# A change to a kernel

A Trainium2 kernel in raw Bass. Each change is traced through the code before it is run; then its result is given, and at the end why.

## The inputs

From the reference program:

~~~python
kernel_name = 'mk_adj_preln_d1_adj_256_b18c82'
_drawn_inputs = setup_inputs
def setup_inputs(seed: int = 0):
    np.random.seed(seed)
    _w = jnp.asarray
    def _rec_inputs():
        import jax
        import jax.numpy as jnp
        _gk = jax.random.key(seed)
        x = -0.000929 + 1 * jax.random.normal(jax.random.fold_in(_gk, 1), (8192, 256), jnp.float32)
        _w = (1.0 + jnp.arange(8192, dtype=jnp.float32)) ** -0.5
        _w = _w / _w.mean()
        _pij = jnp.clip(0.00195312 * _w[:, None] * _w[None, :], 0.0, 1.0)
        _a = jax.random.uniform(jax.random.fold_in(_gk, 2), (8192, 8192)) < _pij
        _a = jnp.logical_or(_a, jnp.eye(8192, dtype=bool))
        _af = _a.astype(jnp.float32)
        _af = _af * jax.random.uniform(jax.random.fold_in(_gk, 3), (8192, 8192), jnp.float32, 0.05, 1)
        adj = _af
        return x, adj
    x, adj = _rec_inputs()
    def _L0_gnn_setup():
        import jax, jax.numpy as jnp
        import numpy as np
        N = 4096
        IN = 256
        H = 8
        D = 32
        ALPHA = 0.2
        key = jax.random.key(seed)
        ks = jax.random.split(key, 9)
        xav = lambda k, sh: jax.random.normal(k, sh, jnp.float32) * np.float32(np.sqrt(2.0 / (sh[0] + sh[-1])))
        return {'x': jax.random.normal(ks[0], (N, IN), jnp.float32), 'adj_matrix': jax.random.uniform(ks[1], (N, N), jnp.float32), 'W': xav(ks[2], (H * D, IN)), 'We': xav(ks[3], (H, 1)), 'be': jnp.zeros((H,), jnp.float32), 'a_src': xav(ks[4], (H, D)), 'a_dst': xav(ks[5], (H, D)), 'Wr': xav(ks[6], (H * D, IN)), 'br': jnp.zeros((H * D,), jnp.float32)}
    _L0_gnn_all = _L0_gnn_setup()
    _L0_gnn_in = {k: v for k, v in _L0_gnn_all.items() if k in ('W', 'We', 'be', 'a_src', 'a_dst', 'Wr', 'br', )}
    del _L0_gnn_all
    return {
        "x": x,
        "adj": adj,
        "L0_gnn_W": _L0_gnn_in["W"],
        "L0_gnn_We": _L0_gnn_in["We"],
        "L0_gnn_be": _L0_gnn_in["be"],
        "L0_gnn_a_src": _L0_gnn_in["a_src"],
        "L0_gnn_a_dst": _L0_gnn_in["a_dst"],
        "L0_gnn_Wr": _L0_gnn_in["Wr"],
        "L0_gnn_br": _L0_gnn_in["br"],
    }
def setup_inputs(seed=0):
    import zlib
    import numpy as np
    out = dict(_drawn_inputs(seed))
    spreads = {'L0_gnn_be': (0.0, 2.0), 'L0_gnn_br': (0.0, 0.1)}
    factors = {'L0_gnn_We': 2.95, 'L0_gnn_a_src': 2.996}
    for name, (base, spread) in spreads.items():
        noise = np.random.default_rng([zlib.crc32(name.encode()), seed]).standard_normal(out[name].shape)
        drawn = base * np.exp(spread * noise) if base else spread * noise
        out[name] = jnp.asarray(drawn.astype(out[name].dtype))
    for name, factor in factors.items():
        out[name] = (out[name] * factor).astype(out[name].dtype)
    return out
~~~

## The kernel

This version passes the check below. Parts that the changes do not touch are left out, as marked.

~~~python
from contextlib import ExitStack
import numpy as np
import concourse.bass as bass
from concourse import mybir
ALU = mybir.AluOpType
ACT = mybir.ActivationFunctionType
F32 = mybir.dt.float32
U32 = mybir.dt.uint32
I32 = mybir.dt.int32
AX_X = mybir.AxisListType.X
P = 128
N = 8192
IN = 256
H = 8
D = 32
HD = H * D
TILES = N // P
UNITS = TILES // 2
ROW = HD + H
# ... lines 20 to 22 left out
PAD = 8
JBITS = 17
# ... lines 25 to 30 stand in the diff
HEAD = 9
WINDOWS = (((0, 8, 16),), ((8, 24, 8),), ((24, 48, 4), (48, 64, 2)), ((64, 128, 2),))
# ... lines 33 to 76 left out
KMAX = 8 * (KLIST // 8 + 1)
# ... lines 78 to 81 left out
OUTS = 6
# ... lines 83 to 87 left out
        self.c, self.t, self.K, self.group, self.place = c, t, group.K, group, place
# ... lines 89 to 103 left out
class Unit:
    def __init__(self, u, K, group, place):
        self.u, self.K, self.group, self.place = u, K, group, place
# ... lines 107 to 112 left out
        cuts = [n * i // self.parts for i in range(self.parts + 1)]
        return list(zip(cuts[:-1], cuts[1:]))
# ... lines 115 to 125 stand in the diff
        self.W, self.D = HEAD + 2 * ks[0], ks[0] + 1
        self.first, self.listed = first, first + self.n
def plan():
    sources, units, groups = [], [], []
# ... lines 130 to 132 left out
        for i, K in enumerate(ks):
# ... lines 134 to 139 left out
    for group in groups[1:]:
        group.ranked_at = min(u for u in range(len(units)) if found[u] >= group.listed)
        group.placed_at = group.ranked_at + 1
        group.dealt_after = min(max(group.placed_at + 1, group.first - 3), group.first - 1)
# ... lines 144 to 152 stand in the diff
            for k in range(lo, hi):
                owner[un.slot(k)] = ("part_sum", part_sums + n + 1)
        for k in range(un.K - un.act_slots, un.K):
# ... lines 156 to 162 stand in the diff
            done = units[un.u - LATE]
            done.store_seq = issued
            issued += 2 if done.partial else 1
        for group in groups[1:]:
# ... lines 167 to 172 left out
    for un in units[-LATE:]:
        un.store_seq = issued
# ... lines 175 to 181 left out
def gat_kernel(nc, x, adj, W, We, be, a_src, a_dst, Wr, br, out):
    table = nc.dram_tensor("table", (N + PAD, ROW), F32, kind="Internal").ap()
    resid = nc.dram_tensor("resid", (N, HD), F32, kind="Internal").ap()
# ... lines 185 to 188 left out
    with ExitStack() as ctx:
        sources, units, groups, found, issued = plan()
        lists = [nc.dram_tensor(f"lists{group.g}", (group.n * P, group.W), F32, kind="Internal").ap() for group in groups]
        def sb(name, shape, dt=F32):
            return ctx.enter_context(nc.sbuf_tensor(name, shape, dt))
        def sem(name):
# ... lines 195 to 212 stand in the diff
        seg_base = {(n, w): sb(f"seg_base{n}_{int(10 * w)}", [P, n * 8]) for n, w in sorted(set(SEGS.values()))}
        s_all = sb("s_all", [P, TILES, H])
        flags = sb("flags", [P, TILES])
        flagT = sb("flagT", [TILES, 1])
# ... lines 217 to 219 left out
        arena = sb("arena", [P, GSLOTS * ROW + 2 * sum(WIDES)])
# ... lines 221 to 249 left out
        lower = sb("lower", [P, P])
        pre = sb("pre", [P, 2, KMAX * H])
        flag8 = sb("flag8", [P, 1])
# ... lines 253 to 260 stand in the diff
        def part(width):
            at[0] += width
            return gflat[:, at[0] - width:at[0]]
        w_sb = part(2 * IN).rearrange("p (q n) -> p q n", q=2)
        wr_sb = part(2 * IN).rearrange("p (q n) -> p q n", q=2)
        a_blk = part(32).rearrange("p (q n) -> p q n", q=2)
        x_sb = part(4 * 2 * IN).rearrange("p (u b n) -> p u b n", u=4, b=2)
# ... lines 268 to 289 stand in the diff
        ushift = sb("ushift", [P, 2])
        uleak = sb("uleak", [P, 2])
        nmax = sb("nmax", [P, 2])
# ... lines 293 to 303 left out
        comb_w = comb_part(PARTS * H).rearrange("p (w h) -> p w h", w=PARTS)
        comb_max, comb_sum, comb_rec = (comb_part(H) for _ in range(3))
# ... lines 306 to 313 stand in the diff
            "comb_weight", "comb_scaled", "comb_done", "comb_out", "pad_out", "base_set",
# ... lines 315 to 324 left out
        def hold(eng, semaphore, value):
            eng.wait_ge(semaphore, value)
            eng.sem_inc(S["held"], 1)
# ... lines 328 to 348 left out
        def own_head(group):
            if group.t0 is None:
                return ids[:, 0:NV], window_scores[:, :, :], window_flags[:, :]
            rows = slice(group.t0, group.t0 + group.n)
# ... lines 353 to 361 left out
        by_unit = lambda a, u: a[bass.ts(u, 2 * P), :].rearrange("(b p) n -> p b n", p=P)
        block = ctx.enter_context(nc.Block())
        @block.sync
# ... lines 365 to 371 stand in the diff
            for q in range(2):
                for r in range(4):
                    h = 4 * q + r
                    for o, a in ((0, a_dst), (H, a_src)):
                        sp.dma_start(a_blk[D * r:D * r + D, q, o + h:o + h + 1],
# ... lines 377 to 383 stand in the diff
            sp.wait_ge(S["window_zero"], 2)
# ... lines 385 to 391 left out
            sp.wait_ge(S["s_done"], 1)
# ... lines 393 to 419 left out
            sp.sem_inc(S["d_u1"], 2)
# ... lines 421 to 423 left out
            def dense_tile(sp, t):
# ... lines 425 to 430 left out
                    sp.dma_start(dres[:, :], resid[bass.ts(t, P), :]).then_inc(S["d_res"], 16)
# ... lines 432 to 446 left out
        @block.gpsimd
# ... lines 448 to 453 stand in the diff
            pool.affine_select(out=ident[:, :], in_=ones[:, :], compare_op=ALU.is_equal, fill=0.0,
# ... lines 455 to 468 left out
            for group in groups:
# ... lines 470 to 473 left out
                for lo, hi in zip(edges[:-1], edges[1:]):
                    last = pool.memset(limits[:, group.g, lo:hi], float(room[lo]))
            last.then_inc(S["consts_set"], 1)
            pool.memset(pad_row[:, 0:HD], 0.0)
# ... lines 478 to 500 stand in the diff
                return S[f"landed{seq % LANES}"]
            def gather(un):
                rec = pairs(record(un), un.K).bitcast(U32)
# ... lines 504 to 509 stand in the diff
                            waited[summed] = value
                            pool.wait_ge(S[summed], value)
                    lane, n = turn(un.gather_seq + k), un.rows(k)
# ... lines 513 to 515 left out
            def store(un):
                pool.wait_ge(S["evac"], un.u + 1)
                lane = turn(un.store_seq)
                if un.partial:
                    row = bass.IndirectOffsetOnAxis(ap=record(un)[:, 0:1].bitcast(U32), axis=0)
                    pool.indirect_dma_start(
                        part_out[:, :], row, out_sb[un.u % OUTS], None).then_inc(lane, 16)
# ... lines 523 to 526 left out
                pool.indirect_dma_start(
                    out[:, :], bass.IndirectOffsetOnAxis(ap=record(un)[:, 0:1].bitcast(U32), axis=0),
                    out_sb[un.u % OUTS], None, compute_op=ALU.add).then_inc(lane, 16)
# ... lines 530 to 536 left out
            def load_dealt(group):
                landed(pool, group.deal_seq + group.n)
                if group.g >= HOMES:
                    before = groups[group.g - HOMES]
                    landed(pool, units[before.first + before.n - 1].store_seq + (2 if before.t0 is None else 1))
                    pool.wait_ge(S["pre_done"], before.first + before.n)
                lane = turn(group.load_seq)
                pool.dma_start(dealt[group.g % HOMES][:, 0:group.n * group.W].rearrange("p (n w) -> p n w", n=group.n),
# ... lines 545 to 550 stand in the diff
                    store(units[un.u - LATE])
                if un.u == comb_store_at:
                    pool.wait_ge(S["comb_done"], 1)
                    pool.dma_start(out[0:P, :], comb_out, accum_op=ALU.add).then_inc(S["comb_out"], 16)
# ... lines 555 to 563 left out
            pool.sem_inc(S["d_free"], 1)
        @block.vector
        def _(dve):
            v = nc.vector
            v.memset(adj_sb[:, 1, :], 0.0).then_inc(S["window_zero"], 1)
            def window_numbers():
# ... lines 570 to 581 left out
                v.tensor_reduce(window_no[:, 2:3], steps3[:, 0:5], AX_X, ALU.add).then_inc(S["window_step"], 1)
                dve.wait_ge(S["window_step"], 12)
                v.tensor_tensor(window_sq, window_no, window_no, ALU.mult).then_inc(S["window_step"], 1)
# ... lines 585 to 590 left out
                for k in range(NV):
                    v.tensor_scalar(window_base[k], window_base[k], window_no[:, k:k + 1], None, ALU.add
                                    ).then_inc(S["window_step"], 1)
                dve.wait_ge(S["window_step"], 17 + NV)
# ... lines 595 to 601 stand in the diff
                dve.wait_ge(S[f"x_in{q}"], 16 * (u // 4) + 16)
                for b in range(2):
                    last = v.bn_stats(stat[:, q, b, :], x_sb[:, q, b, :])
                last.then_inc(S["bn_done"], 1)
                dve.wait_ge(S["bn_done"], u + 1)
                for b in range(2):
# ... lines 608 to 630 stand in the diff
                b, bounds = so.buf, so.bounds
                a = adj_sb[:, b, so.col:so.col + bounds[-1]]
# ... lines 633 to 636 left out
                for s in range(first, end):
                    if so.t is None:
                        dve.wait_ge(S[f"window_in{c}"], 16 * sum(1 for _ in so.windows()))
# ... lines 640 to 650 left out
            def keys(c):
# ... lines 652 to 661 left out
                v.scalar_tensor_tensor(out=jpad[:, 0:VN], in0=val8[:, 0:VN], scalar=0.0, in1=jpad[:, 0:VN],
                                       op0=ALU.is_gt, op1=ALU.mult).then_inc(S["masked_keys"], 1)
# ... lines 664 to 673 left out
            def sort_step(c, m):
# ... lines 675 to 683 left out
                for keys_of, top, done in ((kl, sl, S["sorted_lo"]), (kh, sh, S["sorted_hi"])):
                    if m:
                        dve.wait_ge(done, sorted_before[c] + m - (c if done is S["sorted_lo"] else 0))
# ... lines 687 to 706 left out
            def count(group):
                g, n, K, D = group.g, group.n, group.K, group.D
                rec = stage[g % HOMES][:, 0:n * group.W].rearrange("p (n w) -> p n w", n=n)
                own_ids, own_s, _ = own_head(group)
                va = valid[:, 0:n * K].rearrange("p (n k) -> p n k", n=n)
                sv, av = (w[:, 0:n * D].rearrange("p (n d) -> p n d", n=n) for w in (same, above))
                dg = degree[:, 0:n].unsqueeze(2).to_broadcast([P, n, D])
                dv = numbers[:, 0:D].unsqueeze(1).to_broadcast([P, n, D])
                if group.t0 is None:
                    dve.wait_ge(S["own_in"], 16 * sum(1 for so in sources[:NV] for _ in so.windows()))
                v.tensor_copy(rec[:, :, 0].bitcast(U32), own_ids)
                v.tensor_copy(rec[:, :, 1:HEAD], own_s).then_inc(S["headed"], 1)
                dve.wait_ge(S["decoded"], group.listed)
                places = rec[:, :, HEAD:].bitcast(U32).rearrange("p n (k two) -> p n k two", two=2)[:, :, :, 0]
                v.tensor_scalar(va, places, 0.0, None, ALU.is_gt).then_inc(S["validated"], 1)
                dve.wait_ge(S["validated"], g + 1)
                v.tensor_reduce(degree[:, 0:n], va, AX_X, ALU.add).then_inc(S["counted"], 1)
                dve.wait_ge(S["counted"], g + 1)
                v.tensor_tensor(sv, dg, dv, ALU.is_equal)
                v.tensor_tensor(av, dg, dv, ALU.is_gt).then_inc(S["compared"], 1)
                dve.wait_ge(S["compared"], g + 1)
                v.tensor_reduce(above_sum[:, 0:D], above[:, 0:n * D].rearrange("p (n d) -> p d n", n=n), AX_X, ALU.add
                                ).then_inc(S["above_summed"], 1)
            def place(group):
                g, n, D = group.g, group.n, group.D
                own_flags = own_head(group)[2]
                sv, av, pv = (w[:, 0:n * D].rearrange("p (n d) -> p n d", n=n) for w in (same, above, ps_rank))
                dve.wait_ge(S["rank_ps"], g + 1)
                v.tensor_tensor(av, sv, pv, ALU.mult).then_inc(S["rank_picked"], 1)
                v.tensor_tensor(excess[:, 0:D], ps_above[:, 0:D], limits[:, g, 0:D], ALU.subtract).then_inc(S["over_a"], 1)
                dve.wait_ge(S["rank_picked"], g + 1)
                v.tensor_reduce(rank_f[:, 0:n], av, AX_X, ALU.add).then_inc(S["rank_added"], 1)
                dve.wait_ge(S["over_a"], g + 1)
                v.tensor_reduce(over[:, :], excess[:, 0:D], AX_X, ALU.max).then_inc(S["over_b"], 1)
                dve.wait_ge(S["rank_added"], g + 1)
                v.tensor_copy(rank[:, g % HOMES, 0:n], rank_f[:, 0:n]).then_inc(S["ranked"], 1)
                dve.wait_ge(S["over_b"], g + 1)
                dve.wait_ge(S["flag_b"], group.listed)
                v.tensor_tensor(own_flags, own_flags, over[:, 0:1].to_broadcast([P, n]), ALU.max
                                ).then_inc(S["over_c"], 1)
# ... lines 747 to 777 left out
            def evacuate(un):
                u = un.u
                dve.wait_ge(S["tile_sum"], u + 1)
# ... lines 781 to 786 stand in the diff
                v.tensor_tensor(out_sb[u % OUTS].rearrange("p (h d) -> p h d", d=D),
                                ps_sum[:, u % 2, 0:HD].rearrange("p (h d) -> p h d", d=D),
                                rinv[:, u % 2, :].unsqueeze(2).to_broadcast([P, H, D]), ALU.mult).then_inc(S["evac"], 1)
            def combine_clear():
                v.memset(adj_sb[:, 1, 0:PARTS * (HD + ML)], 0.0).then_inc(S["comb_clear"], 1)
                dve.wait_ge(S["comb_clear"], 1)
                v.memset(comb_ml[:, :, 0:H], NEG).then_inc(S["comb_clear"], 1)
            def combine_shift():
                dve.wait_ge(S["comb_in"], 16 * 2 * sum(len(rows) for rows in WINDOWS))
# ... lines 796 to 800 left out
            def combine_out():
                dve.wait_ge(S["comb_exp"], 1)
                v.tensor_tensor(comb_w, comb_w, comb_ml[:, :, H:ML], ALU.mult).then_inc(S["comb_mul"], 1)
                dve.wait_ge(S["comb_mul"], 1)
                v.tensor_reduce(comb_sum, comb_w.rearrange("p w h -> p h w"), AX_X, ALU.add).then_inc(S["comb_summed"], 1)
                dve.wait_ge(S["comb_summed"], 1)
                v.reciprocal(comb_rec, comb_sum).then_inc(S["comb_inv"], 1)
# ... lines 808 to 815 left out
                v.tensor_reduce(comb_out, comb.rearrange("p w n -> p n w"), AX_X, ALU.add).then_inc(S["comb_done"], 1)
# ... lines 817 to 832 left out
                    decode(c)
# ... lines 834 to 846 stand in the diff
            for un in units:
# ... lines 848 to 889 left out
            def dense_tile(dve, t):
                    n = dve.snap(done)
                    dve.wait_ge(S["d_adj"], n * 16 + 16)
                    v.tensor_scalar(bias_m, a_t, 0.0, NEG, ALU.is_le, ALU.mult).then_inc(S["d_mask"], 1)
                    hold(dve, S["d_mask"], n + 1)
                    def scores(g, h, b):
                        u = [u_sb[b][:, r * HALF:(r + 1) * HALF] for r in range(2)]
                        def leak(r):
                            v.scalar_tensor_tensor(out=u[r], in0=u[r], scalar=ALPHA, in1=u[r],
                                                   op0=ALU.mult, op1=ALU.max).then_inc(S["d_leak"], 1)
                        hold(dve, S["d_pv"], g + 1)
                        v.tensor_scalar(u[0], a_t[:, 0:HALF], we_all[:, bass.ds(h, 1)],
                                        s_all[:, bass.ds(t, 1), bass.ds(h, 1)].rearrange("p a h -> p (a h)"),
                                        ALU.mult, ALU.add).then_inc(S["d_own"], 1)
                        for r in range(2):
                            dve.wait_ge(S[f"d_dst{r}"], n * (16 * H) + (h * 16 + 16))
                            w = dst_bc[:, r * HALF:(r + 1) * HALF]
                            v.tensor_tensor(w, w, bias_m[:, r * HALF:(r + 1) * HALF], ALU.add).then_inc(S["d_w"], 1)
                        for r in range(2):
                            hold(dve, S["d_src"] if r else S["d_own"], g + 1)
                            hold(dve, S["d_w"], g * 2 + (r + 1))
                            v.tensor_tensor_reduce(u[r], u[r], dst_bc[:, r * HALF:(r + 1) * HALF], 1.0, -3e38,
                                                   ALU.add, ALU.max, umax[:, r:r + 1]).then_inc(S["d_u1"], 1)
# ... lines 913 to 924 left out
                    def finish(g, h, b):
# ... lines 926 to 929 left out
                        v.reciprocal(urec[:, b:b + 1], uden[:, b:b + 1]).then_inc(S["d_rec"], 1)
                        dve.wait_ge(S["d_rec"], g + 1)
                        dve.wait_ge(S["d_oT"], g + 1)
                        v.scalar_tensor_tensor(out=dout[:, bass.ts(h, D)], in0=ps_out[:, b, :],
                                               scalar=urec[:, b:b + 1], in1=dres[:, bass.ts(h, D)],
                                               op0=ALU.mult, op1=ALU.add).then_inc(S["d_fin"], 1)
# ... lines 936 to 950 left out
        def _(act):
            s = nc.scalar
            act.wait_ge(S["eps_set"], 1)
            def centre(u, q):
                act.wait_ge(S["nmean_done"], u + 1)
# ... lines 956 to 962 stand in the diff
            def turned(u, q):
                act.wait_ge(S["hnT_ps"], u + 1)
                s.activation(hnT[:, q % 2, :, :], ps_hnT[:, q % 2, :, :], ACT.Copy).then_inc(S["hnT_done"], 1)
            def copies(u, q):
                act.wait_ge(S["proj_done"], u + 1)
                if not isinstance(u, int) or u >= 2:
                    half = u // 2 if isinstance(u, int) else u >> 1
                    act.wait_ge(S[f"hd_out{q % 2}"], half * 16)
                    act.wait_ge(S["s_done"], u - 1)
# ... lines 972 to 978 stand in the diff
                deviation(u, u % 4)
# ... lines 980 to 982 left out
                    copies(u - 2, (u - 2) % 4)
# ... lines 984 to 989 stand in the diff
                listed(act, un)
# ... lines 991 to 993 left out
                for h in range(H):
                    last = s.activation(pv[:, h, :], pairs(rec, K)[:, :, 1], ACT.Identity,
                                        scale=we_all[:, h:h + 1], bias=rec[:, 1 + h:2 + h])
                last.then_inc(S["pre_all"], 1)
                act.wait_ge(S["pre_all"], un.u + 1)
                for i, tail in enumerate(un.tails):
                    if tail < K:
                        rows, cells = slice(P - P // 4 * (i + 1), P - P // 4 * i), slice(tail * H, K * H)
                        last = s.activation(pre[rows, b, cells], ones[rows, 0:1].to_broadcast([P // 4, (K - tail) * H]),
                                            ACT.Copy, scale=NEG)
                last.then_inc(S["pre_done"], 1) if un.tails[0] < K else act.sem_inc(S["pre_done"], 1)
            def exps(un):
# ... lines 1006 to 1012 left out
                for k in range(K - un.act_slots, K):
                    for h in range(H):
# ... lines 1015 to 1025 stand in the diff
            done = act.alloc_register("dense_act")
            act.reg_mov(done, 0)
            act.wait_ge(S["gr_ready"], 1)
            def dense_tile(act, t):
                    n = act.snap(done)
                    def edge_scores(g, h, b):
                        hold(act, S["d_pv"], g + 1)
                        half = slice(HALF, N)
                        s.activation(u_sb[b][:, half], a_t[:, half], ACT.Identity, scale=we_all[:, bass.ds(h, 1)],
                                     bias=s_all[:, bass.ds(t, 1), bass.ds(h, 1)].rearrange("p a h -> p (a h)")
# ... lines 1036 to 1042 left out
                    def sums_out(g, b):
                        act.wait_ge(S["d_acc"], g + 1)
                        s.activation(ot_sb[:, b, :], ps_acc[:, b, :], ACT.Copy).then_inc(S["d_ot"], 1)
                    def head(g, h, b, first=False, last=False):
# ... lines 1047 to 1049 left out
                        for q in range(16):
# ... lines 1051 to 1056 left out
                            s.activation(pt_sb[q % 4], ps_pt[q % 4], ACT.Copy).then_inc(S["d_ev"], 1)
# ... lines 1058 to 1069 left out
                    act.sem_inc(S["d_free"], 1)
# ... lines 1071 to 1073 left out
        def _(pe):
# ... lines 1075 to 1089 left out
            def turn(u, q):
                pe.wait_ge(S["hn_done"], u + 1)
                for b in range(2):
                    for c in range(2):
                        last = m.transpose(ps_hnT[:, q % 2, b, c * P:(c + 1) * P],
                                           hn[:, q % 2, b, c * P:(c + 1) * P], ident[:, :])
                last.then_inc(S["hnT_ps"], 1)
            def maps(u, q):
# ... lines 1098 to 1122 stand in the diff
                    pe.wait_ge(S["evac"], u - 1)
                for n, (lo, hi) in enumerate(un.dve_parts()):
# ... lines 1125 to 1135 left out
            def ranks(group):
                n, D = group.n, group.D
                rv = ps_rank[:, 0:n * D].rearrange("p (n d) -> p n d", n=n)
                if group.g == 0:
                    pe.wait_ge(S["lower_set"], 1)
                pe.wait_ge(S["above_summed"], group.g + 1)
                m.matmul(ps_above[:, 0:D], ones[:, :], above_sum[:, 0:D], start=True, stop=True)
                m.matmul(ps_rank[:, 0:n * D], lower[:, :], same[:, 0:n * D], start=True, stop=False)
                for i in range(n):
                    m.matmul(rv[:, i, :], ones[:, :], above_sum[:, 0:D], start=False, stop=False)
                    for j in range(i):
                        m.matmul(rv[:, i, :], ones[:, :], same[:, j * D:(j + 1) * D], start=False,
# ... lines 1148 to 1157 stand in the diff
            pe.wait_ge(S["over_c"], len(groups))
            pe.wait_ge(S["flag_b"], len(sources))
            pe.wait_ge(S["window_or"], 1)
            m.transpose(ps_flag[0:TILES, 0:P], flags[:, :], ident[:, :]).then_inc(S["fl_t"], 1)
# ... lines 1162 to 1164 left out
            pe.sem_inc(S["d_pv"], 2)
            pe.sem_inc(S["d_used"], 4)
# ... lines 1167 to 1169 left out
            def dense_tile(pe, t):
                    n = pe.snap(done)
                    def turn_back(g, b):
                        hold(pe, S["d_ot"], g + 1)
                        m.transpose(ps_out[:, b, :], ot_sb[:, b, :], ident[0:D, 0:D]).then_inc(S["d_oT"], 1)
                    def head(h, b, landed, first=False):
# ... lines 1176 to 1199 left out
                        pe.sem_inc(S["d_pv"], 1)
                        pe.sem_inc(S["d_acc"], 1)
# ... lines 1202 to 1211 left out
def kernel(**inputs):
# ... lines 1213 to 1218 left out
    for name in _INS:
        a = _np.ascontiguousarray(inputs[name])
        arrays[f"in_{name}_dram"] = a
        args.append(nc.dram_tensor(f"in_{name}_dram", a.shape, _mybir.dt.from_np(a.dtype), kind="ExternalInput").ap())
    for i, (shape, dtype) in enumerate(_OUTS):
        dt = _mybir.dt.from_np(_np.dtype(dtype))
        args.append(nc.dram_tensor(f"out_{i}_dram", shape, dt, kind="ExternalOutput").ap())
# ... lines 1226 to 1229 left out
~~~

## The check

Each version is built for the chip and then run in the instruction-level simulator with its race detector on. The run must end, and the outputs must be finite and agree with the reference within bounds. A version can fail by a data race, a semaphore race, a deadlock, NaN or inf, wrong values, a read of memory that it has not written, or a refusal by the build. The simulator fills memory that was never written with NaN and refuses most reads of bytes that still belong to an earlier tile. The race detector takes semaphore waits and drains, with what follows from them, as order. Queue order serves between TensorE's matmuls and transposes, except in the row-tile case below; on another engine it does not order a compute instruction's write after an earlier compute instruction's read, whatever the distance. It also counts as data races, when nothing orders them, two engines on one PSUM bank and 32-partition quadrant, reads included; two matmuls from different row tiles of one tiling mode into one bank and quadrant; and two Pool instructions in which different Q7 cores both read or both write the same 16 partitions, the cores being counted from each operand's start partition. A wait on an engine's compute instruction covers its earlier compute instructions. Most reads of SBUF or PSUM bytes last written under another tensor's name are refused, padding included.

## Change 1, to the kernel above

~~~diff
--- before.py
+++ after.py
@@ -25,6 +25,8 @@
 LOW = (1 << JBITS) - 1
 GSLOTS = 86
 LANES = 4
+LAPS = (67, 67)
+RES_AT = (18, 5, 5, 4)
 PIECES = 8
 PIECE = N // PIECES
 FIRST = 1
@@ -115,11 +117,15 @@
     def rows(self, k):
         return P - sum(P // 4 for tail in self.tails if k >= tail)
     def slots(self, lo, hi):
-        at, n = (self.ring + lo) % GSLOTS, hi - lo
-        first = min(n, GSLOTS - at)
-        return [(lo, at, first)] + ([(lo + first, 0, n - first)] if n > first else [])
+        runs = []
+        for k in range(lo, hi):
+            if runs and self.cells[k] == runs[-1][1] + runs[-1][2]:
+                runs[-1][2] += 1
+            else:
+                runs.append([k, self.cells[k], 1])
+        return [tuple(run) for run in runs]
     def slot(self, k):
-        return self.slots(k, k + 1)[0][1]
+        return self.cells[k]
 class Group:
     def __init__(self, g, t0, ks, first):
         self.g, self.t0, self.ks, self.n, self.K = g, t0, ks, len(ks), ks[0]
@@ -144,9 +150,15 @@
         group.loaded_after = min(group.dealt_after + 1, group.first - 1)
         assert group.placed_at < group.dealt_after <= group.loaded_after < group.first
     groups[0].deal_seq, groups[0].load_seq = 0, NV
+    laps = LAPS
     at, owner, part_sums, acts, issued = 0, [None] * GSLOTS, 0, 0, NV + 1
     for un in units:
-        un.ring = at
+        un.cells = []
+        for _ in range(un.K):
+            un.cells.append(at)
+            at += 1
+            if at == (laps[0] if laps else GSLOTS):
+                at, laps = 0, laps[1:]
         un.free_at = [owner[un.slot(k)] for k in range(un.K)]
         un.parts_before, un.act_before = part_sums, acts
         for n, (lo, hi) in enumerate(un.dve_parts()):
@@ -156,7 +168,6 @@
             owner[un.slot(k)] = ("tile_sum", un.u + 1)
         part_sums += un.parts
         acts += un.act_slots
-        at = (at + un.K) % GSLOTS
         un.gather_seq = issued
         issued += un.K
         if un.u >= LATE:
@@ -195,18 +206,20 @@
             return ctx.enter_context(nc.semaphore(name))
         banks = ctx.enter_context(nc.psum_tensor("banks", [P, 8, 512], F32))
         ps_hnT = banks[:, 0:2, :].rearrange("p u (b n) -> p u b n", b=2)
+        ps_turn = banks[:, 4:6, :].rearrange("p u (b n) -> p u b n", b=2)
         ps_hd = banks[:, 2:6, 0:ROW + H].rearrange("p (u b) n -> p u b n", u=2)
-        ps_res = banks[:, 6:8, :].rearrange("p u (b n) -> p u b n", b=2)
+        ps_res = banks[:, 2:4, :].rearrange("p u (b n) -> p u b n", b=2)
         ps_w, ps_w2 = banks[:, 6, :], banks[:, 7, :]
         ps_sum = banks[:, 0:2, 0:ROW]
         ps_pt = [banks[:, q, :] for q in (2, 3, 6, 7)]
         ps_acc = banks[0:D, 4:6, 0:P]
         ps_out = banks[:, 4:6, 256:256 + D]
-        ps_rank, ps_above = banks[:, 2, :], banks[:, 3, :]
+        ps_rank, ps_above = banks[:, 6, :], banks[:, 7, :]
         ps_flag, ps_flag_row = banks[:, 6, :], banks[:, 7, :]
         ident = sb("ident", [P, P])
         ones = sb("ones", [P, P])
-        w_all = sb("w_all", [P, 2, 528])
+        w_all = sb("w_all", [P, 2, ROW + H])
+        wr_all = sb("wr_all", [P, 2, HD])
         eps = sb("eps", [P, 1])
         be_all = sb("be_all", [P, H])
         we_all = sb("we_all", [P, H])
@@ -253,8 +266,10 @@
         rmax = sb("rmax", [P, H])
         rinv = sb("rinv", [P, 2, H])
         w_flat = w_all[:, :, :].rearrange("p c n -> p (c n)")
+        wr_flat = wr_all[:, :, :].rearrange("p c n -> p (c n)")
         more_out = sb("more_out", [P, OUTS - 4, HD])
-        out_sb = [w_flat[:, i * HD:(i + 1) * HD] for i in range(4)] + [more_out[:, i, :] for i in range(OUTS - 4)]
+        out_sb = ([w_flat[:, i * HD:(i + 1) * HD] for i in range(2)] + [more_out[:, i, :] for i in range(OUTS - 4)]
+                  + [wr_all[:, i, :] for i in range(2)])
         pad_row = pre[0:PAD, 0, 0:ROW]
         gflat = arena
         at = [0]
@@ -268,22 +283,29 @@
         hn = part(2 * 2 * IN).rearrange("p (u b n) -> p u b n", u=2, b=2)
         hnT = part(2 * 2 * IN).rearrange("p (u b n) -> p u b n", u=2, b=2)
         hd_sb = part(2 * 2 * (ROW + H)).rearrange("p (u b n) -> p u b n", u=2, b=2)
-        rt_sb = part(2 * 2 * HD).rearrange("p (u b n) -> p u b n", u=2, b=2)
-        br_all = part(HD)
         window_base = [part(8 * so.segs) for so in sources[:NV]]
         window_u = part(NV).bitcast(U32)
         window_no, window_sq, row_no, steps3 = (part(n) for n in (NV, NV, 1, 8))
         stat = part(4 * 12).rearrange("p (u b n) -> p u b n", u=4, b=2)
         mv = part(4 * 4).rearrange("p (u b n) -> p u b n", u=4, b=2)
-        nmean = part(4 * 2).rearrange("p (u b) -> p u b", u=4)
-        rstd = part(4 * 2).rearrange("p (u b) -> p u b", u=4)
         sdev = part(4 * 2).rearrange("p (u b) -> p u b", u=4)
+        assert at[0] <= LAPS[0] * ROW
+        at[0] = LAPS[0] * ROW
+        xr_sb = part(3 * 2 * IN).rearrange("p (u b n) -> p u b n", u=3, b=2)
+        hr = part(2 * 2 * IN).rearrange("p (u b n) -> p u b n", u=2, b=2)
+        hrT = part(2 * 2 * IN).rearrange("p (u b n) -> p u b n", u=2, b=2)
+        rt_sb = part(2 * 2 * HD).rearrange("p (u b n) -> p u b n", u=2, b=2)
+        br_row = gflat[0:1, at[0]:at[0] + HD]
+        rest = part(GSLOTS * ROW - at[0])
         assert at[0] <= GSLOTS * ROW
+        nmean = sb("nmean", [P, UNITS, 2])
+        rstd = sb("rstd", [P, UNITS, 2])
+        shift = sb("shift", [P, UNITS, 2])
         bias_m = gflat[:, 0:N]
         dst_bc = gflat[:, N:2 * N]
         u_sb = [adj_sb[:, 1, :], gflat[:, 2 * N:3 * N]]
         a_t = adj_sb[:, 0, :]
-        pt_sb = [pre[:, 0, 0:512], pre[:, 1, 0:512], w_all[:, 0, 0:512], w_all[:, 1, 0:512]]
+        pt_sb = [pre[:, 0, 0:512], pre[:, 1, 0:512], w_flat[:, 0:512], wr_flat[:, 0:512]]
         h_sb = [work[:, 0:TILES * D], work[:, TILES * D:2 * TILES * D]]
         ot_sb = gflat[0:D, 3 * N:3 * N + 2 * P].rearrange("p (b n) -> p b n", b=2)
         umax = sb("umax", [P, 2])
@@ -306,8 +328,8 @@
         comb_out = comb_part(HD)
         S = {n: sem(n) for n in (
             "ones_set", "held", "ident_set", "blk_zero", "blk_in", "w_in", "small_in", "wt_done", "wt_copied",
-            "x_in0", "x_in1", "x_in2", "x_in3", "x_free", "bn_done", "mv_done", "sd_done", "eps_set", "nmean_done", "rstd_done", "hn_done", "hnT_ps", "hnT_done",
-            "proj_done", "hd_copied", "s_done", "res_done", "br_added",
+            "x_in0", "x_in1", "x_in2", "x_in3", "bn_done", "mv_done", "sd_done", "eps_set", "nmean_done", "rstd_done", "hn_done", "hnT_ps", "hnT_done",
+            "proj_done", "hd_copied", "s_done", "rest_zero", "shifted", "xr_in0", "xr_in1", "xr_in2", "hr_done", "hr_turned", "hrT_done", "res_ps", "res_copied",
             "hd_out0", "hd_out1", "res_out0", "res_out1", "pad_set",
             "window_zero", "window_in0", "window_in1", "window_in2", "window_in3", "window_step", "own_out", "own_in",
             "window_or", "ids_set", "comb_clear", "comb_in", "comb_maxed", "comb_shift", "comb_exp", "comb_mul", "comb_summed", "comb_inv",
@@ -365,7 +387,8 @@
         def _(sp):
             sp.dma_start(w_sb, W.rearrange("(q p) n -> p q n", p=P)).then_inc(S["w_in"], 16)
             sp.dma_start(wr_sb, Wr.rearrange("(q p) n -> p q n", p=P)).then_inc(S["w_in"], 16)
-            sp.dma_start(br_all, br.partition_broadcast(P)).then_inc(S["small_in"], 16)
+            sp.wait_ge(S["rest_zero"], 1)
+            sp.dma_start(br_row, br.rearrange("(a n) -> a n", a=1)).then_inc(S["small_in"], 16)
             sp.dma_start(be_all[:, :], be.partition_broadcast(P)).then_inc(S["small_in"], 16)
             sp.dma_start(we_all[:, :], We.rearrange("h a -> (h a)").partition_broadcast(P)).then_inc(S["small_in"], 16)
             sp.wait_ge(S["blk_zero"], 1)
@@ -377,7 +400,7 @@
                                      a[h, :].rearrange("(d a) -> d a", a=1)).then_inc(S["blk_in"], 16)
             def load_x(u):
                 if u >= 4:
-                    sp.wait_ge(S["x_free"], u - 3)
+                    sp.wait_ge(S["hn_done"], u - 3)
                 sp.dma_start(x_sb[:, u % 4, :, :], by_unit(x, u)).then_inc(S[f"x_in{u % 4}"], 16)
             for u in range(4):
                 load_x(u)
@@ -448,6 +471,7 @@
         def _(pool):
             pool.memset(ones[:, :], 1.0).then_inc(S["ones_set"], 1)
             pool.memset(eps[:, :], EPS).then_inc(S["eps_set"], 1)
+            pool.memset(rest, 0.0).then_inc(S["rest_zero"], 1)
             pool.memset(a_blk, 0.0).then_inc(S["blk_zero"], 1)
             pool.iota(ids[:, :], pattern=[[P, TILES]], base=0, channel_multiplier=1).then_inc(S["ids_set"], 1)
             pool.wait_ge(S["ones_set"], 1)
@@ -478,23 +502,11 @@
             pool.memset(pad_row[:, HD:ROW], NEG).then_inc(S["pad_set"], 1)
             pool.wait_ge(S["pad_set"], 1)
             pool.dma_start(table[0:PAD, :], pad_row).then_inc(S["pad_out"], 16)
-            pool.wait_ge(S["small_in"], 48)
             with pool.Fori(0, UNITS // 2) as i:
                 for q in range(2):
                     u = 2 * i + q
                     pool.wait_ge(S["hd_copied"], u + 1)
                     pool.dma_start(by_unit(table[PAD:PAD + N, :], u), hd_sb[:, q, :, 0:ROW]).then_inc(S[f"hd_out{q}"], 16)
-                    pool.wait_ge(S["res_done"], u + 1)
-                    nc.gpsimd.tensor_tensor(rt_sb[:, q, :, :], rt_sb[:, q, :, :],
-                                            br_all.unsqueeze(1).to_broadcast([P, 2, HD]), ALU.add
-                                            ).then_inc(S["br_added"], 1)
-                    pool.wait_ge(S["br_added"], u + 1)
-                    pool.dma_start(by_unit(resid, u), rt_sb[:, q, :, :]).then_inc(S[f"res_out{q}"], 16)
-                    pool.dma_start(by_unit(out, u), rt_sb[:, q, :, :]).then_inc(S[f"res_out{q}"], 16)
-            for b in range(2):
-                for q, each in (("hd_out", 16), ("res_out", 32)):
-                    pool.wait_ge(S[f"{q}{b}"], each * (UNITS // 2))
-            pool.wait_ge(S["pad_out"], 16)
             def turn(seq):
                 if seq >= LANES:
                     pool.wait_ge(S[f"landed{seq % LANES}"], 16 * (seq // LANES))
@@ -504,6 +516,9 @@
                 listed(pool, un)
                 waited = {"part_sum": 0, "tile_sum": 0}
                 for k in range(un.K):
+                    if un.free_at[k] is None and un.cells[k] == LAPS[0]:
+                        pool.wait_ge(S["res_out0"], 32 * (UNITS // 2))
+                        pool.wait_ge(S["res_out1"], 32 * (UNITS // 2))
                     if un.free_at[k]:
                         summed, value = un.free_at[k]
                         if value > waited[summed]:
@@ -545,6 +560,10 @@
                                lists[group.g].rearrange("(n p) w -> p n w", p=P)).then_inc(lane, 16)
             deal(groups[0])
             load_dealt(groups[0])
+            for q in range(2):
+                pool.wait_ge(S[f"hd_out{q}"], 16 * (UNITS // 2))
+            pool.wait_ge(S["pad_out"], 16)
+            pool.wait_ge(S["s_done"], UNITS)
             for un in units:
                 gather(un)
                 if un.u >= LATE:
@@ -595,7 +614,7 @@
             for c in range(2):
                 dve.wait_ge(S["wt_done"], c + 1)
                 v.tensor_copy(w_all[:, c, 0:HD], ps_w[:, 0:HD])
-                v.tensor_copy(w_all[:, c, 272:528], ps_w[:, HD:2 * HD])
+                v.tensor_copy(wr_all[:, c, :], ps_w[:, HD:2 * HD])
                 v.tensor_copy(w_all[:, c, HD:HD + 16], ps_w2[:, 0:16]).then_inc(S["wt_copied"], 1)
             dve.wait_ge(S["small_in"], 48)
             def normalize(u, q):
@@ -608,23 +627,14 @@
                     last = v.bn_aggr(mv[:, q, b, :], stat[:, q, b, :])
                 last.then_inc(S["mv_done"], 1)
                 dve.wait_ge(S["mv_done"], u + 1)
-                v.tensor_scalar(nmean[:, q, :], mv[:, q, :, 0], -1.0, None, ALU.mult).then_inc(S["nmean_done"], 1)
+                v.tensor_scalar(nmean[:, u, :], mv[:, q, :, 0], -1.0, None, ALU.mult).then_inc(S["nmean_done"], 1)
             def scales(u, q):
                 dve.wait_ge(S["sd_done"], u + 1)
-                v.reciprocal(rstd[:, q, :], sdev[:, q, :]).then_inc(S["rstd_done"], 1)
+                v.reciprocal(rstd[:, u, :], sdev[:, q, :]).then_inc(S["rstd_done"], 1)
             def add_biases(u, q):
                 dve.wait_ge(S["hd_copied"], u + 1)
                 v.tensor_tensor(s_all[:, bass.ts(u, 2), :], hd_sb[:, q % 2, :, ROW:ROW + H],
                                 be_all[:, :].unsqueeze(1).to_broadcast([P, 2, H]), ALU.add).then_inc(S["s_done"], 1)
-                if u >= 2:
-                    dve.wait_ge(S[f"res_out{q % 2}"], u // 2 * 32)
-                for b in range(2):
-                    last = v.scalar_tensor_tensor(out=rt_sb[:, q % 2, b, :], in0=ps_res[:, q % 2, b, :],
-                                                  scalar=rstd[:, q, b:b + 1], in1=x_sb[:, q, b, :],
-                                                  op0=ALU.mult, op1=ALU.add)
-                last.then_inc(S["res_done"], 1)
-                dve.wait_ge(S["res_done"], u + 1)
-                dve.sem_inc(S["x_free"], 1)
             sorted_before = [2 * sum(so.rounds for so in sources[:c]) for c in range(len(sources))]
             def scan(c, first, end):
                 so = sources[c]
@@ -781,6 +791,8 @@
                 if un.partial:
                     v.tensor_copy(ml[:, u, H:ML], ps_sum[:, u % 2, HD:ROW])
                 v.reciprocal(rinv[:, u % 2, :], ps_sum[:, u % 2, HD:ROW]).then_inc(S["recip"], 1)
+                if u == OUTS - 2:
+                    dve.wait_ge(S["res_ps"], UNITS)
                 if u >= OUTS:
                     landed(dve, units[u - OUTS].store_seq + (2 if units[u - OUTS].partial else 1))
                 dve.wait_ge(S["recip"], u + 1)
@@ -834,13 +846,16 @@
             for u in range(UNITS):
                 normalize(u, u % 4)
                 windows_beside(u)
+                if u == UNITS - 2:
+                    count(groups[0])
                 scales(u, u % 4)
                 if u >= 2:
                     add_biases(u - 2, (u - 2) % 4)
+            place(groups[0])
             add_biases(UNITS - 2, 2)
-            count(groups[0])
             add_biases(UNITS - 1, 3)
-            place(groups[0])
+            dve.wait_ge(S["rstd_done"], UNITS)
+            v.tensor_tensor(shift[:, :, :], nmean[:, :, :], rstd[:, :, :], ALU.mult).then_inc(S["shifted"], 1)
             dve.wait_ge(S["over_c"], 1)
             v.tensor_reduce(flags[:, 0:1], window_flags[:, :], AX_X, ALU.max).then_inc(S["window_or"], 1)
             done_finds = NV
@@ -956,7 +971,7 @@
                 if not isinstance(u, int) or u >= 2:
                     act.wait_ge(S["hnT_ps"], u - 1)
                 for b in range(2):
-                    last = s.activation(hn[:, q % 2, b, :], x_sb[:, q, b, :], ACT.Relu, bias=nmean[:, q, b:b + 1])
+                    last = s.activation(hn[:, q % 2, b, :], x_sb[:, q, b, :], ACT.Relu, bias=nmean[:, u, b:b + 1])
                 last.then_inc(S["hn_done"], 1)
             def deviation(u, q):
                 s.activation(sdev[:, q, :], mv[:, q, :, 1], ACT.Sqrt, bias=eps[:, :]).then_inc(S["sd_done"], 1)
@@ -972,7 +987,7 @@
                 act.wait_ge(S["rstd_done"], u + 1)
                 for b in range(2):
                     last = s.activation(hd_sb[:, q % 2, b, :], ps_hd[:, q % 2, b, :], ACT.Copy,
-                                        scale=rstd[:, q, b:b + 1])
+                                        scale=rstd[:, u, b:b + 1])
                 last.then_inc(S["hd_copied"], 1)
             for u in range(UNITS):
                 centre(u, u % 4)
@@ -984,6 +999,30 @@
             turned(UNITS - 1, 3)
             copies(UNITS - 2, 2)
             copies(UNITS - 1, 3)
+            def load_again(r):
+                act.dma_start(xr_sb[:, r % 3, :, :], by_unit(x, r)).then_inc(S[f"xr_in{r % 3}"], 16)
+            def residual_step(r):
+                if r < UNITS:
+                    act.wait_ge(S[f"xr_in{r % 3}"], 16 * (r // 3 + 1))
+                    for b in range(2):
+                        last = s.activation(hr[:, r % 2, b, :], xr_sb[:, r % 3, b, :], ACT.Relu, bias=shift[:, r, b:b + 1],
+                                            scale=rstd[:, r, b:b + 1])
+                    last.then_inc(S["hr_done"], 1)
+                if 1 <= r <= UNITS:
+                    act.wait_ge(S["hr_turned"], r)
+                    if r >= 3:
+                        act.wait_ge(S["res_ps"], r - 2)
+                    s.activation(hrT[:, (r - 1) % 2, :, :], ps_turn[:, (r - 1) % 2, :, :], ACT.Copy).then_inc(S["hrT_done"], 1)
+                    if r + 2 < UNITS:
+                        load_again(r + 2)
+                if r >= 2:
+                    act.wait_ge(S["res_ps"], r - 1)
+                    if r >= 4:
+                        act.wait_ge(S[f"res_out{r % 2}"], 32 * (r // 2 - 1))
+                    s.activation(rt_sb[:, r % 2, :, :], ps_res[:, r % 2, :, :], ACT.Copy).then_inc(S["res_copied"], 1)
+                    act.wait_ge(S["res_copied"], r - 1)
+                    act.dma_start(by_unit(out, r - 2), rt_sb[:, r % 2, :, :]).then_inc(S[f"res_out{r % 2}"], 16)
+                    act.dma_start(by_unit(resid, r - 2), rt_sb[:, r % 2, :, :]).then_inc(S[f"res_out{r % 2}"], 16)
             def prepare(un):
                 K, b = un.K, un.u % 2
                 rec = record(un)
@@ -1015,11 +1054,21 @@
                         g = gath[:, un.slot(k), h * D:(h + 1) * D]
                         last = s.activation(g, g, ACT.Copy, scale=gath[:, un.slot(k), HD + h:HD + h + 1])
                     last.then_inc(S["act_weighted"], 1)
+            for r in range(3):
+                load_again(r)
+            act.wait_ge(S["shifted"], 1)
             prepare(units[0])
+            for r in range(RES_AT[0]):
+                residual_step(r)
             for un in units:
                 if un.u + 1 < len(units):
                     prepare(units[un.u + 1])
                 exps(un)
+                for r in range(sum(RES_AT[:un.u + 1]), sum(RES_AT[:un.u + 2])):
+                    residual_step(r)
+                if un.u + 2 == len(RES_AT):
+                    residual_step(UNITS)
+                    residual_step(UNITS + 1)
                 if un.u == comb_shift_at:
                     act.wait_ge(S["comb_shift"], 1)
                     s.activation(comb_w, comb_w, ACT.Exp).then_inc(S["comb_exp"], 1)
@@ -1098,25 +1147,39 @@
                 pe.wait_ge(S["hnT_done"], u + 1)
                 if not isinstance(u, int) or u >= 2:
                     pe.wait_ge(S["hd_copied"], u - 1)
-                    pe.wait_ge(S["res_done"], u - 1)
                 q = q % 2
                 for b in range(2):
                     for c in range(2):
                         rows = hnT[:, q, b, c * P:(c + 1) * P]
-                        m.matmul(ps_hd[:, q, b, :], rows, w_all[:, c, 0:272], start=(c == 0), stop=(c == 1))
-                    for c in range(2):
-                        rows = hnT[:, q, b, c * P:(c + 1) * P]
-                        last = m.matmul(ps_res[:, q, b, :], rows, w_all[:, c, 272:528], start=(c == 0), stop=(c == 1))
+                        last = m.matmul(ps_hd[:, q, b, :], rows, w_all[:, c, :], start=(c == 0), stop=(c == 1))
                 last.then_inc(S["proj_done"], 1)
             turn(0, 0)
             for u in range(1, 4):
                 turn(u, u)
                 maps(u - 1, u - 1)
-            with pe.Fori(1, UNITS // 4) as i:
+            with pe.Fori(1, UNITS // 4 - 1) as i:
                 for q in range(4):
                     turn(4 * i + q, q)
                     maps(4 * i + (q - 1), (q - 1) % 4)
-            maps(UNITS - 1, 3)
+            def residual_step(r):
+                if r < UNITS:
+                    pe.wait_ge(S["hr_done"], r + 1)
+                    if r >= 2:
+                        pe.wait_ge(S["hrT_done"], r - 1)
+                        pe.wait_ge(S["res_copied"], r - 1)
+                    for b in range(2):
+                        for c in range(2):
+                            m.transpose(ps_turn[:, r % 2, b, c * P:(c + 1) * P], hr[:, r % 2, b, c * P:(c + 1) * P], ident[:, :])
+                    m.matmul(ps_res[:, r % 2, :, :], ident[:, :], xr_sb[:, r % 3, :, :], start=True, stop=False)
+                    m.matmul(ps_res[:, r % 2, :, :], ones[0:1, :], br_row.unsqueeze(1).to_broadcast([1, 2, HD]),
+                             start=False, stop=False).then_inc(S["hr_turned"], 1)
+                if r >= 1:
+                    pe.wait_ge(S["hrT_done"], r)
+                    for b in range(2):
+                        for c in range(2):
+                            last = m.matmul(ps_res[:, (r - 1) % 2, b, :], hrT[:, (r - 1) % 2, b, c * P:(c + 1) * P],
+                                            wr_all[:, c, :], start=False, stop=(b == 1 and c == 1))
+                    last.then_inc(S["res_ps"], 1)
             def tile_sums(un):
                 u, K = un.u, un.K
                 if u >= 2:
@@ -1148,10 +1211,21 @@
                                  stop=(i == n - 1 and j == i - 1))
                 m.matmul(ps_above[:, 0:D], ones[:, :], above_sum[:, 0:D], start=True, stop=True
                          ).then_inc(S["rank_ps"], 1)
+            for u in range(UNITS - 4, UNITS):
+                turn(u, u % 4)
+                maps(u - 1, (u - 1) % 4)
+                if u == UNITS - 2:
+                    ranks(groups[0])
+            maps(UNITS - 1, 3)
             pe.wait_ge(S["hd_copied"], UNITS)
-            ranks(groups[0])
+            for r in range(RES_AT[0]):
+                residual_step(r)
             for un in units:
                 tile_sums(un)
+                for r in range(sum(RES_AT[:un.u + 1]), sum(RES_AT[:un.u + 2])):
+                    residual_step(r)
+                if un.u + 2 == len(RES_AT):
+                    residual_step(UNITS)
                 for group in groups[1:]:
                     if group.ranked_at == un.u:
                         ranks(group)
~~~

### Trace

1. Hunks in order.
- Constants `LAPS`, `RES_AT`.
- `slots`/`slot` read `un.cells`. `plan` deals cells in two laps of 67, then laps of 86.
- PSUM: `ps_turn` takes banks 4-5, `ps_res` 2-3, `ps_rank`/`ps_above` 6-7.
- `w_all` is split into `w_all` and `wr_all`, and `out_sb` is reordered.
- Arena: `xr_sb`, `hr`, `hrT`, `rt_sb`, `br_row`, `rest` start at cell 67. `nmean`, `rstd`, `shift` become tensors of their own.
- Semaphores: `x_free`, `res_done`, `br_added` go; `rest_zero`, `shifted`, `xr_in*`, `hr_*`, `hrT_done`, `res_*` arrive.
- SP: `br` goes to one row, and x loads wait on `hn_done`.
- Pool: `rest` memset, residual work removed, the `hd_out`/`pad_out` waits moved below `load_dealt`, a wait at cell 67.
- DVE: `count`/`place` of group 0 moved, `shift` added, a `res_ps` wait in `evacuate`.
- ACT and PE: `residual_step`; `ranks(groups[0])` moved to u = 30.

2. Sizes. TILES = 64, UNITS = 32, ROW = 264. Cell 67 starts at 17688; 19 cells hold 5016 floats. xr 1536 + hr 1024 + hrT 1024 + rt 1024 = 4608, leaving `rest` 408 floats, which hold the 256 of `br_row`. `w_all` 2x272 plus `wr_all` 2x256 is 1056 floats, the same as 2x528. The three new tensors add 768 bytes per partition; the total cannot be formed from the printed lines.

3. x ring. Does `load_x(4)` overwrite slot 0 early? It waits `hn_done` >= 1, which is ACT's read of unit 0. ACT had waited `nmean_done`, which follows the DVE `bn_stats` read. No residual reader of `x_sb` remains, so the removed `x_free` wait is replaced.

4. Residual pipeline, r = 0, 1, 2. ACT step 0 writes `hr[0]`; PE step 0 waits `hr_done` 1, transposes into bank 4, and starts bank 2 with `ident` times `xr` and the bias row. ACT step 1 waits `hr_turned` 1, copies `hrT[0]`, then loads unit 3 into xr slot 0, whose PE and ACT reads lie before `hr_turned` 1. PE step 1 waits `hrT_done` 1 and gives `res_ps` 1. ACT step 2 waits `res_ps` 1, copies bank 2, waits `res_copied` 1 and stores. PE step 2 waits `res_copied` 1 before reusing bank 2. PE step r needs ACT step r, which needs only PE step r-1: no cycle.

5. Middle and last trips. At r = 18 (after exps 0 on ACT, tile sums 0 on PE), `rt_sb[0]` needs `res_out0` >= 32*8 = 256, the sixteen DMAs of units 0 to 14 of even parity, all that were issued. Step 29 loads unit 31; ACT steps 32 and 33 follow un.u = 2, as does PE's step 32. RES_AT sums to 32. Final counts are 512 on each `res_out`, matching `32 * (UNITS // 2)`.

6. Accumulation flags. The first ps_res matmul starts all 512 columns of one bank; the bias and the four weight matmuls use `start=False`. The PSUM rule in the Trainium skill makes these add where the bits were set. ps_turn lies in other banks, so its transposes clear nothing there. Algebra: relu(rstd*x + nmean*rstd) equals rstd*relu(x - mean), so values agree.

7. Does `br_row` reach PE written? DVE waits `small_in` 48, later gives `shifted`; ACT waits that, then `hr_done` goes to PE. Closed. The K=1 bias matmul uses partition 0 only; no second row tile of its mode meets it.

8. Group 0 ranks. DVE `count` sits at u = 30 after `normalize(30)`; it needs `decoded` and `own_in`, and the own scores concern rows 0-127, for which SP waits `s_done` 1. PE reaches `ranks` after `maps(29)`; this gives `proj_done` 30, so ACT's `copies(29)` and DVE's `add_biases(29)` proceed before `place`. Banks 6-7 are not touched by residual steps. No hang.

9. Cells. Cell 67 is first dealt at index 201. Pool waits there for all residual stores, which need units 0-2 gathered and summed. The wait would hang only if the first three K exceed 201 in total; the K list is left out, so this stays open.

10. `wr_all` as `out_sb[4]`: `evacuate` at u = OUTS - 2 = 4 waits `res_ps` 32, reached after tile sums 2. Output accumulation into `out` by late stores lies behind Pool's cell-67 wait if that cell has come by then.

11. Moved Pool waits. Before, Pool held `hd_out*`, `res_out*` and `pool.wait_ge(S["pad_out"], 16)` ahead of `deal(groups[0])` and `load_dealt(groups[0])`. Now those two come first. Which later accesses leaned on the old order? Arena overwrites by `gather` still follow `hd_out`, `pad_out` and `s_done` 32. The table gathers do as well.

12. `pad_row = pre[0:PAD, 0, 0:ROW]` is the source of `pool.dma_start(table[0:PAD, :], pad_row).then_inc(S["pad_out"], 16)`. Who next writes `pre[:, 0]`? ACT's `prepare(units[0])`, with b = 0: it fills `pv` for eight heads, all partitions. `pv` is evidently the view of `pre[:, b]` (its definition is left out; `exps` and the tail fill use the same place).

13. ACT's last waits before that write: `shifted` 1 from DVE, and `listed(act, un)`, the landing of the group's load. Before the change, Pool issued that load after `pad_out` 16, so the landing implied the pad read was over. Now the load's lane counts come from DMAs issued with no `pad_out` wait; `shifted` comes from DVE, whose printed chain (`hd_copied`, `rstd_done`, `rank_ps`) never touches `pad_out`.

14. Could queue order serve? Pad store and load are both Pool DMAs, but the Trainium skill's DMA page says that two DMAs through one engine are not ordered as to completion, and that the completion semaphore is the ordering available. The detector counts waits. So the pad DMA's read of `pre[0:8, 0, ...]` and ACT's write are unordered. In time the pad store is surely finished, so values are unaffected. Lines 991-993 are left out and could hold a wait; the earlier code had no need of one.

15. Weighing. The residual machinery, banks and cell laps hold on the printed lines. The moved `pad_out` wait leaves a DMA read and an ACT write of `pre` without an edge, on every schedule. The possible hang at cell 67 rests on unseen K. The forecast is a data race on `pre` at `prepare(units[0])`.

Verdict before the run: it fails with a data race (chance of passing: 27 in 100).

### Result

The version passed the check. It also gave the right result on a Trainium2 chip.

## Why change 1 passed

A near version failed with a data race:

~~~text
RaceCondition: Single-core race (core 0)
WRITE(arena) without proper synchronization with prior op READ(arena) which is DVE instruction #722, but this WRITE is only synchronized with DVE instructions through #720. The current op is SDMA packets on SWDGE queue 0 (qPoolDynamic) engines 0,1,2,3,4,5,6,7,8,9,10,11,12,13,14,15 (#58 on engine 0).
Prior Instruction I-9938 : DVE TensorTensor wait:S[hd_copied]>=31 out=[dt.float32@s_all_set+480:[[512, 128], [1, 16]]] in=[dt.float32@arena_set+5416:[[26016, 128], [272, 2], [1, 8]], dt.float32@be_all_set:[[8, 128], [0, 2], [1, 8]]] op=AluOpType.add  update:S[s_done]++1
[cut]
~~~

From that version to this one:

~~~diff
--- before.py
+++ after.py
@@ -296,5 +296,6 @@
         hrT = part(2 * 2 * IN).rearrange("p (u b n) -> p u b n", u=2, b=2)
         rt_sb = part(2 * 2 * HD).rearrange("p (u b n) -> p u b n", u=2, b=2)
-        br_row = part(HD)[0:1, :]
+        br_row = gflat[0:1, at[0]:at[0] + HD]
+        rest = part(GSLOTS * ROW - at[0])
         assert at[0] <= GSLOTS * ROW
         nmean = sb("nmean", [P, UNITS, 2])
@@ -329,5 +330,5 @@
             "ones_set", "held", "ident_set", "blk_zero", "blk_in", "w_in", "small_in", "wt_done", "wt_copied",
             "x_in0", "x_in1", "x_in2", "x_in3", "bn_done", "mv_done", "sd_done", "eps_set", "nmean_done", "rstd_done", "hn_done", "hnT_ps", "hnT_done",
-            "proj_done", "hd_copied", "s_done", "shifted", "xr_in0", "xr_in1", "xr_in2", "hr_done", "hr_turned", "hrT_done", "res_ps", "res_copied",
+            "proj_done", "hd_copied", "s_done", "rest_zero", "shifted", "xr_in0", "xr_in1", "xr_in2", "hr_done", "hr_turned", "hrT_done", "res_ps", "res_copied",
             "hd_out0", "hd_out1", "res_out0", "res_out1", "pad_set",
             "window_zero", "window_in0", "window_in1", "window_in2", "window_in3", "window_step", "own_out", "own_in",
@@ -387,4 +388,5 @@
             sp.dma_start(w_sb, W.rearrange("(q p) n -> p q n", p=P)).then_inc(S["w_in"], 16)
             sp.dma_start(wr_sb, Wr.rearrange("(q p) n -> p q n", p=P)).then_inc(S["w_in"], 16)
+            sp.wait_ge(S["rest_zero"], 1)
             sp.dma_start(br_row, br.rearrange("(a n) -> a n", a=1)).then_inc(S["small_in"], 16)
             sp.dma_start(be_all[:, :], be.partition_broadcast(P)).then_inc(S["small_in"], 16)
@@ -470,4 +472,5 @@
             pool.memset(ones[:, :], 1.0).then_inc(S["ones_set"], 1)
             pool.memset(eps[:, :], EPS).then_inc(S["eps_set"], 1)
+            pool.memset(rest, 0.0).then_inc(S["rest_zero"], 1)
             pool.memset(a_blk, 0.0).then_inc(S["blk_zero"], 1)
             pool.iota(ids[:, :], pattern=[[P, TILES]], base=0, channel_multiplier=1).then_inc(S["ids_set"], 1)
@@ -561,4 +564,5 @@
                 pool.wait_ge(S[f"hd_out{q}"], 16 * (UNITS // 2))
             pool.wait_ge(S["pad_out"], 16)
+            pool.wait_ge(S["s_done"], UNITS)
             for un in units:
                 gather(un)
~~~

The easiest place to break was the reuse of the early arena cells by the first gathers. `hd_sb` lies in the first lap, and `add_biases` on DVE reads its last eight columns. The old Pool loop waited `S["res_done"]` up to 32; DVE posted that after the same unit's bias add, so the wait covered the read. The change deletes it. It also moves `place(groups[0])` ahead of `add_biases(UNITS - 2, 2)`, so order taken from the placement stops before the last two bias adds. The `hd_out` waits cover only the DMA's read of `hd_sb`.

The message shows that gap. `s_all_set+480` is tile 60 and the wait is `hd_copied` >= 31, so the reader is the bias add of unit 30. Its input at `arena_set+5416` is `hd_sb` at 5152 plus ROW. The writer is a Pool DMA, likely the gather into cell 20 or cell 21, the two cells that this read touches, ordered only through DVE #720, likely in `place`. `pool.wait_ge(S["s_done"], UNITS)` before the gathers waits for all 32 bias adds and closes it. The rule is the checker's: a wait on an engine's compute instruction covers its earlier compute instructions, not the later ones.

The trace in hindsight. Step 14 went wrong. It said that two DMAs through one engine "are not ordered as to completion" and concluded that the pad DMA's read of `pre` had no edge to ACT's write. The Trainium skill's DMA page limits this: when a later descriptor of one queue of an engine completes, an earlier one is guaranteed to have finished reading, though not writing. Only the read of `pad_row` matters here. `pool.dma_start(table[0:PAD, :], pad_row)` precedes the 128-partition load of `load_dealt(groups[0])` on the same Pool queue, and ACT's `listed(act, un)` was taken in step 13 to wait for that load. So the landing likely covers the pad read; the passing version does not have that fault. Step 15 repeats the error where it says that the read and the write stand "without an edge, on every schedule". Gathers that read the pad rows still wait `pad_out`.

Step 11 listed `s_done` 32 but never said which read it protects, nor that `place` now precedes the last bias adds. Step 9's possible hang did not occur.

To carry over. When a wait is removed or moved, list every reader of the reused bytes on each engine and check that a remaining wait or drain, or what follows from them, covers that read (for a compute read, a wait on that engine's compute instruction at or after it does; one on an earlier instruction does not). For a DMA source, check whether a later DMA on the same queue and engines has a waited completion, since the DMA page gives that as order for reads.
